# A change to a kernel

A Trainium2 kernel in raw Bass. Each change is traced through the code before it is run; then its result is given, and at the end why.

## The inputs

The reference program's inputs, by name, type and shape:

~~~text
x: float32 [4, 512, 512]
fside_BxSxS_0: float32 [4, 512, 512]
cond_512: float32 [4, 128]
L0_cond_w: float32 [512]
L0_cond_u: float32 [512]
L0_attn_Wq: float32 [512, 512]
L0_attn_Wk: float32 [512, 512]
L0_attn_Wv: float32 [512, 512]
L0_attn_Wg: float32 [512, 512]
L0_attn_Wo: float32 [512, 512]
L0_attn_gamma: float32 [512]
L0_attn_beta: float32 [512]
L0_cond2_w: float32 [512]
L0_cond2_u: float32 [512]
L0_ffn_gate_weight: float32 [16, 512]
L0_ffn_e_score_correction_bias: float32 [16]
L0_ffn_gate_proj: float32 [16, 352, 512]
L0_ffn_up_proj: float32 [16, 352, 512]
L0_ffn_down_proj: float32 [16, 512, 352]
L0_ffn_shared_gate_w: float32 [704, 512]
L0_ffn_shared_up_w: float32 [704, 512]
L0_ffn_shared_down_w: float32 [512, 704]
L1_cond_w: float32 [512]
L1_cond_u: float32 [512]
L1_attn_W_in: float32 [2192, 512]
L1_attn_W_theta: float32 [32, 512]
L1_attn_W_lambda: float32 [16, 512]
L1_attn_W_out: float32 [512, 1024]
L1_attn_B_bias: float32 [1, 64]
L1_attn_C_bias: float32 [1, 64]
L1_attn_A_log: float32 [16]
L1_attn_D_param: float32 [16]
L1_attn_dt_bias: float32 [16]
L1_cond2_w: float32 [512]
L1_cond2_u: float32 [512]
L1_ffn_gate_w: float32 [2048, 512]
L1_ffn_up_w: float32 [2048, 512]
L1_ffn_down_w: float32 [512, 2048]
~~~

## The kernel

This version passes the check below. Parts that the changes do not touch are left out, as marked.

~~~python
from contextlib import ExitStack
import concourse.bass as bass
from concourse import mybir
import numpy as np
F32 = mybir.dt.float32
F32R = mybir.dt.float32r
BF16 = mybir.dt.bfloat16
U32 = mybir.dt.uint32
ALU = mybir.AluOpType
ACT = mybir.ActivationFunctionType
AX = mybir.AxisListType
P = 128
NB, T, D = 4, 512, 512
NC = D // P
NT = T // P
# ... lines 16 to 21 stand in the diff
GUW, DW = 2 * NC * P, D
TOPK = 6
SLOTS = 256
NTL = (NB * T * TOPK + NE * (SLOTS - 1)) // SLOTS
CAP = NB * T
# ... lines 27 to 37 left out
    def __init__(self, sem, per, unit=1, before=0):
        self.sem, self.per, self.unit, self.before = sem, per, unit, before
    def at(self, b, k):
        return (b * self.per + k + self.before) * self.unit
def constant_table():
    parts = {}
    eye = np.eye(P)
    parts["ident"] = eye
    parts["ones"] = np.ones((P, P))
    parts["avg_d"] = np.full((P, P), 1.0 / D)
    parts["shift"] = np.eye(P, k=1)
# ... lines 49 to 58 stand in the diff
        rope[m, m + SN // 2] = 1.0
    parts["rope"] = rope
    parts["avg_n"] = np.full((P, SN), 1.0 / SN)
    parts["avg_h"] = np.full((P, SN), 1.0 / SH)
    parts["tri"] = np.triu(np.ones((P, P)))
    parts["low16"] = np.tile(np.tril(np.ones((NE, NE)), -1).reshape(1, -1), (P, 1))
    parts["low4"] = np.tile(np.tril(np.ones((4, 4)), -1).reshape(1, -1), (P, 1))
    expert = np.arange(NE)
    parts["ebase"] = np.tile(expert * CAP - 1.0, (P, 1))
    parts["eidx"] = np.tile(expert, (P, 1))
    parts["cidx"] = np.tile(np.arange(TOPK), (P, 1))
    parts["jidx"] = np.tile(np.arange(NTL), (P, 1))
    parts["tokid"] = np.arange(NB * NT) * P + np.arange(P)[:, None]
    parts["eps"] = np.tile(np.array([[1e-5, 1.1920929e-07, 1.0, 0.0]]), (P, 1))
    at, n = {}, 0
    for k, v in parts.items():
        at[k] = (n, v.shape[1])
        n += v.shape[1]
    return at, np.concatenate(list(parts.values()), 1).astype(np.float32)
def value_selectors():
    selv = np.zeros((P, GK, HPC, GK), np.float32)
    for h in range(HPC):
        for v in range(GK):
            selv[h * GK + v, v, h, :] = 1.0
    return selv.reshape(P, -1)
def expert_rows():
    sel = np.zeros((3, NE, NE * EI), np.float32)
    for e in range(NE):
        sel[:, e, e * EI:(e + 1) * EI] = 1.0
    return sel.reshape(3 * NE, -1)
# ... lines 89 to 94 stand in the diff
    d_gu = nc.dram_tensor("scratch_gu", [NE, P, 2 * NC, EI], F32, kind="Internal").ap()
    d_ids = nc.dram_tensor("scratch_ids", [NE * CAP, 1], U, kind="Internal").ap()
    d_y = nc.dram_tensor("scratch_y", [NTL * SLOTS, D], F32, kind="Internal").ap()
    ctx = ExitStack()
    with ctx:
        def sb(name, cols, parts=P):
            return ctx.enter_context(nc.sbuf_tensor("sb_" + name, [parts, cols], F32))
        def ev(name, per, unit=1, before=0):
            return Event(ctx.enter_context(nc.semaphore(name)), per, unit, before)
        def series(name, steps, once=False):
            sem = ctx.enter_context(nc.semaphore(name))
            return [Event(sem, 0 if once else steps, 1, i) for i in range(steps)]
        banks = [ctx.enter_context(nc.psum_tensor(f"bank{i}", [P, 512], F32)) for i in range(8)]
        def bank(i, rows=P):
            return banks[i][0:rows, :]
        passed = ctx.enter_context(nc.semaphore("passed"))
        def hold(eng):
            eng.sem_inc(passed, 1)
        const = sb("const", ctab.shape[1])
        def cst(name, rows=P):
            a, n = cat[name]
            return const[0:rows, a:a + n]
        eps_ln, eps_rms, one = (const[:, cat["eps"][0] + i:cat["eps"][0] + i + 1] for i in range(3))
        xT = sb("xT", NC * T)
        hT = sb("hT", NC * T)
# ... lines 120 to 122 left out
        def carve(n, parts=P):
            pos[0] += n
            return small[0:parts, pos[0] - n:pos[0]]
        wu = carve(LAYERS * 2 * NC)
# ... lines 127 to 133 left out
        gb = carve(2 * NC)
        gate_bias = carve(NE)
        comb = carve(NT * NE)
        gwT = carve(NC * NE)
# ... lines 138 to 153 left out
        NTK = NT * TOPK
# ... lines 155 to 159 left out
        tile_tab = comb.bitcast(U), gwT.bitcast(U)
        WCOLS = 17408
        work = sb("work", WCOLS)
        def w(a, n, parts=P):
            assert a + n <= WCOLS, (a, n)
            return work[0:parts, a:a + n]
# ... lines 166 to 176 stand in the diff
        setup_pe, wo_beta = series("setup_pe", 2, once=True)
        setup_act, wo_scaled = series("setup_act", 2, once=True)
# ... lines 179 to 198 left out
        prep_a = ev("prep_a", 0)
        prep_q = ev("prep_q", 0)
# ... lines 201 to 217 stand in the diff
        h1_ready, m_mask, m_slot = series("row_dve", 3)
        ln_cent = ev("ln_cent", NC)
# ... lines 220 to 298 left out
        def ch(ap, c):
            return ap[:, c * T:(c + 1) * T]
        def r3(ap, n):
            return ap.rearrange("p (a n) -> p a n", n=n)
# ... lines 303 to 324 stand in the diff
        zeros = inter[1][:, 0:NE * CAP // P]
        ekp, eup = (R[2][:, i * 1024:(i + 1) * 1024] for i in range(2))
        nf2, nb2 = (R[3][:, i * 1024:(i + 1) * 1024] for i in range(2))
        fmin_e, fmin_u = small2[:, 4 * T:5 * T], w(16896, T)
        fch = [big[:, 11264 + s * T:11264 + (s + 1) * T] for s in range(2)]
        egu = [w(a, 2 * NC * EC * P).rearrange("p (a o) -> p a o", o=EC * P) for a in (10240, 0, 3584)]
        edn = [w(a, EC * D) for a in (13312, 6656, 8192)]
        hg = [r3(big[:, a:a + 2 * D], D) for a in (768, 9408)]
        yo = [w(14848 + s * 1024, 1024) for s in range(2)]
        xt = [r3(xT[:, s * 1024:(s + 1) * 1024], SLOTS) for s in range(2)]
        einter = [hT[:, s * 768:(s + 1) * 768] for s in range(2)]
        esg = big[:, 0:768]
        NIN, NQV = 4, 3
# ... lines 338 to 406 left out
        block = ctx.enter_context(nc.Block())
# ... lines 408 to 419 stand in the diff
                    sp.wait_ge(r_done.sem, r_done.at(m - 2, 1))
                sp.dma_start(fch[m % 2], A["fT"][b][c]).then_inc(ld_f[m % 2].sem, 16)
            def lay_out(e):
                n = 0
                while n < EI:
                    t, at = divmod(ST * P + e * EI + n, P)
                    k = min(P - at, EI - n)
                    src = A["moe_w"][t][:, 0:GUW].rearrange("p (a o) -> p a o", o=P)[:, :, at:at + k]
                    sp.dma_start(d_gu[e][:, :, n:n + k], src).then_inc(relaid.sem, 16)
                    n += k
            pieces = sum((ST * P + (e + 1) * EI - 1) // P - (ST * P + e * EI) // P + 1 for e in range(NE))
# ... lines 431 to 441 stand in the diff
                b, _, c = pair_of(m)
                sp.wait_ge(r_done.sem, r_done.at(m, 1))
                for g in range(2):
                    sp.dma_start(d_r[b, g][:, c, :], ch(R[g], c)).then_inc(st_r[m % 2].sem, 16)
            def load_prep(i):
                if i >= NIN:
                    sp.wait_ge(prep_q.sem, i - NIN + 1)
                sp.dma_start(pin[i % NIN], A["w_fq"][i] if i < NFQ else A["w_mx"][i - NFQ])\
                  .then_inc(prep_ld[i % NIN].sem, 16)
            def store_prep(i):
                s = i % 2
                sp.wait_ge(prep_c.sem, i + 1)
                if i < NFQ:
                    dst = scratch_fq[i // 4][:, :, (i % 4) * P:(i % 4 + 1) * P]
                else:
                    k = i - NFQ
                    dst = scratch_mx[k // 12][(k // 4) % 3][:, :, (k % 4) * P:(k % 4 + 1) * P]
                sp.dma_start(dst, r3(pt_[s], P)).then_inc(prep_st[s].sem, 16)
# ... lines 460 to 488 left out
            for b in range(NB):
                if b + 1 < NB:
                    if b:
                        sp.wait_ge(st_x1.sem, st_x1.at(b - 1, 1))
                    sp.dma_start(r3(X1[(b + 1) % 2], T), A["xT"][b + 1]).then_inc(ld_x.sem, 16)
                m0 = NC * (b + 1)
# ... lines 495 to 503 stand in the diff
                    sp.dma_start(d_h[b * T + t * P:b * T + (t + 1) * P, :], hrow[t % 2])\
# ... lines 505 to 551 left out
            for b in range(NB):
# ... lines 553 to 564 left out
                for ib in range(FB):
# ... lines 566 to 568 left out
                    elif ib == 1:
# ... lines 570 to 577 left out
            sp.dma_start(out[NB - 1], r3(X2[(NB - 1) % 2][:, :], T)).then_inc(stored.sem, 16)
# ... lines 579 to 641 stand in the diff
                for k in range(NC):
                    pe.wait_ge(ln_cent.sem, ln_cent.at(b, k + 1))
                    for oc in range(NC):
                        mm = pe.matmul(bank(OB[oc]), wo[:, k, oc * P:(oc + 1) * P], ch(yT, k),
# ... lines 646 to 648 left out
                    if k == 0:
                        for q in range(NC):
                            pe.wait_ge(ln_sq.sem, ln_sq.at(b, q + 1))
                            mm = pe.matmul(bank(6), cst("avg_d"), ch(ysq, q), start=(q == 0), stop=(q == NC - 1))
                        mm.then_inc(ln_var.sem, 1)
            def route_and_share(b):
# ... lines 655 to 675 left out
                for j in range(ST):
                    for which, event, free in ((0, m_gate, m_silu), (1, m_up, m_prod)):
                        if j:
                            pe.wait_ge(free.sem, free.at(b, j))
                        for k in range(NC):
                            a = (which * NC + k) * P
                            mm = pe.matmul(bank(4 + which), shw[j][:, a:a + P], ch(h1, k),
                                           start=(k == 0), stop=(k == NC - 1))
                        mm.then_inc(event.sem, 1)
                    if j == 1:
                        pe.wait_ge(m_mask.sem, m_mask.at(b, 1))
                        pe.matmul(bank(7)[:, 64:128], cst("tri"), rk[:, 448:512], start=True, stop=True)
                        pe.matmul(bank(7)[:, 128:192], cst("ones"), rk[:, 448:512], start=True, stop=True)\
                          .then_inc(m_pref.sem, 1)
# ... lines 690 to 706 stand in the diff
                for c in range(NC):
# ... lines 708 to 711 left out
            def expert_x(j):
                pe.wait_ge(e_rows[j % 2].sem, 32 * (j // 2 + 1))
                for s in range(2):
                    if j:
                        pe.wait_ge(e_xt.sem, e_xt.at(j - 1, s + 1))
                    for c in range(NC):
                        mm = pe.transpose(bank(XB[s])[:, c * P:(c + 1) * P], hg[j % 2][:, s, c * P:(c + 1) * P], idn)
# ... lines 719 to 776 left out
            for b in range(NB):
# ... lines 778 to 788 left out
                for i in range(NT * 4):
                    k, m = i // 4, (2, 3, 0, 1)[i % 4]
                    if i == 2:
# ... lines 792 to 797 left out
                        pe.matmul(bank(5, SN), cst("avg_h", SH), dtt, start=True, stop=True).then_inc(s_dtavg.sem, 1)
# ... lines 799 to 973 left out
        def ratio_exps(act, m, second):
# ... lines 975 to 977 left out
            else:
                act.wait_ge(r_min.sem, r_min.at(m, 1))
                act.activation(ekp[:, T:2 * T], fmin_e, ACT.Exp)
# ... lines 981 to 990 stand in the diff
            act.activation(dec0, dec0, ACT.Exp, scale=-1.0).then_inc(setup_act.sem, 1)
# ... lines 992 to 998 stand in the diff
                for n in steps:
                    if n % 3 == 0:
# ... lines 1001 to 1033 stand in the diff
                act.wait_ge(ln_var.sem, ln_var.at(b, 1))
                act.activation(sdv, bank(6), ACT.Sqrt, bias=eps_ln).then_inc(ln_sd.sem, 1)
                for c in range(NC):
                    act.wait_ge(x1a.sem, x1a.at(b, c + 1))
                    act.activation(ch(h1, c), ch(X1[b % 2], c), ACT.Sigmoid).then_inc(sig1.sem, 1)
                act.wait_ge(m_logit.sem, m_logit.at(b, 1))
                act.activation(comb, bank(7)[:, 0:NT * NE], ACT.Sigmoid).then_inc(m_score.sem, 1)
                for t in range(NT):
# ... lines 1042 to 1044 left out
                    act.activation(hrow[t % 2], bank(4 + t % 2), ACT.Copy).then_inc(m_hrow.sem, 1)
# ... lines 1046 to 1074 left out
            def expert_y(j):
                for s in range(2):
# ... lines 1077 to 1081 left out
                    act.activation(yo[j % 2][:, s * D:(s + 1) * D], bank(s), ACT.Copy).then_inc(e_y.sem, 1)
            expert_xt(0)
            for j in range(NTL):
# ... lines 1085 to 1097 left out
                for i in prep_tiles(j - 1):
# ... lines 1099 to 1101 left out
                    act.activation(pt_[i % 2], bank(7), ACT.Copy).then_inc(prep_c.sem, 1)
# ... lines 1103 to 1105 left out
            def sigmoid2(b, k):
                act.wait_ge(x2_ready.sem, x2_ready.at(b, k + 1))
                act.activation(tile_of(hT, k), tile_of(X2[b % 2], k), ACT.Sigmoid).then_inc(sig2.sem, 1)
            for k in range(NT):
                sigmoid2(0, k)
            for b in range(NB):
                act.wait_ge(s_proj.sem, s_proj.at(b, 1))
                act.activation(vt, bank(2)[64:64 + SH, :], ACT.Copy).then_inc(s_raw.sem, 1)
# ... lines 1114 to 1117 left out
                act.activation(lamt, bank(2)[96:96 + SH, :], ACT.Sigmoid).then_inc(s_th.sem, 1)
# ... lines 1119 to 1148 left out
                def normalise(k):
                    act.wait_ge(s_yr.sem, s_yr.at(b, k + 1))
                    act.activation(Yt[k % 2], Yt[k % 2], ACT.Copy, scale=ss[:, 2:3]).then_inc(s_yn.sem, 1)
# ... lines 1152 to 1156 left out
                for k in range(NT):
# ... lines 1158 to 1168 left out
                    act.activation(ss[:, 1:2], ss[:, 0:1], ACT.Sqrt, bias=eps_rms, scale=1.0 / DI).then_inc(s_yss.sem, 1)
                normalise(NT - 1)
                y_evacuate(NT - 1)
                for k in range(NT):
                    act.wait_ge(x3_ready.sem, x3_ready.at(b, k + 1))
                    act.activation(tile_of(hT, k), tile_of(X2[b % 2], k), ACT.Sigmoid).then_inc(sig3.sem, 1)
                for i in range(FB * NT + 1):
                    if b + 1 < NB and i >= 8 and i % 2 == 0 and i < 16:
                        sigmoid2(b + 1, (i - 8) // 2)
                    if i < NT:
                        act.wait_ge(f_tq.sem, f_tq.at(b, i + 1))
                        act.activation(xqT[:, :, i * P:(i + 1) * P], r3(bank(6), P), ACT.Copy).then_inc(f_xT.sem, 1)
# ... lines 1181 to 1185 left out
                    if i:
# ... lines 1187 to 1189 left out
                            act.wait_ge(f_down.sem, f_down.at(b, ib - 1))
                        act.activation(hqT[ib % 2][:, :, t * P:(t + 1) * P], r3(bank(6), P), ACT.Copy)\
# ... lines 1192 to 1210 stand in the diff
                for i in range(NTK):
                    tk = b * NT + i // TOPK
# ... lines 1213 to 1216 left out
            for j in range(NTL):
# ... lines 1218 to 1220 left out
                elif j:
# ... lines 1222 to 1269 left out
        def _(dve):
            tt, ts, stt = dve.tensor_tensor, dve.tensor_scalar, dve.scalar_tensor_tensor
            def bcast(ap, n):
                return ap.unsqueeze(2).to_broadcast([ap.shape[0], ap.shape[1], n])
# ... lines 1274 to 1311 left out
            def ratio_step(r):
# ... lines 1313 to 1316 left out
                if step % 3 == 0:
                    done = r_exp if step == 0 else r_exp2
                    dve.wait_ge(done.sem, done.at(m, 1))
# ... lines 1320 to 1323 left out
                    for a in range(2):
                        src = ekp[:, a * T:(a + 1) * T]
# ... lines 1326 to 1352 left out
            def gate0(b):
                for c in range(NC):
                    dve.wait_ge(sig0.sem, sig0.at(b, c + 1))
                    q = tt(ch(hT, c), ch(hT, c), ch(R[0], c), ALU.mult)
                q.then_inc(h0_ready.sem, 1)
            ratio_start(0)
            for r in range(24):
                if r == 21:
# ... lines 1361 to 1382 stand in the diff
                dve.wait_ge(ln_sd.sem, ln_sd.at(b, 1))
# ... lines 1384 to 1386 left out
                for oc in range(NC):
                    dve.wait_ge(o_done.sem, o_done.at(b, oc + 1))
                    tt(ch(ysq, oc), bank(OB[oc]), sdv, ALU.mult)
                    dve.drain()
                    stt(out=ch(x, oc), in0=ch(ysq, oc), scalar=wob[:, oc:oc + 1], in1=ch(x, oc),
# ... lines 1392 to 1397 left out
            def route(b):
                sc = comb
                sfc, pr, grp, gcm, grk = rk[:, 64:128], rk[:, 128:224], rk[:, 224:240], rk[:, 240:304], rk[:, 304:320]
                gcm2, rnk, wsum, mask = rk[:, 320:384], rk[:, 384:448], rk[:, 512:520], rk[:, 448:512]
# ... lines 1402 to 1412 left out
                def ranks(val, n, c1, c2, low, rank):
                    v3 = r3(val, n)
                    others = v3.unsqueeze(2).to_broadcast([P, NT, n, n])
                    own = v3.unsqueeze(3).to_broadcast([P, NT, n, n])
# ... lines 1417 to 1433 left out
                ts(mask, rnk, TOPK - 0.5, None, ALU.is_lt).then_inc(m_mask.sem, 1)
# ... lines 1435 to 1457 left out
            def place(b):
# ... lines 1459 to 1469 left out
                dst = sel_slot[:, b * NTK:(b + 1) * NTK]
# ... lines 1471 to 1474 left out
                dve.tensor_copy(slot_u[b % 2], dst).then_inc(m_slot.sem, 1)
                dve.drain()
            def tile_tables():
# ... lines 1478 to 1505 left out
                NALL = NB * NTK
                dims = [P, NALL, NE]
                own, off, phys = rk[:, 1024:1024 + NALL * NE], rk[:, 512:512 + NALL], rk[:, 640:640 + NALL]
# ... lines 1509 to 1520 left out
            def pads(i):
                dve.memset(egu[i][:, :, EI:EC * P], 0.0)
                dve.memset(edn[i][:, 2 * D:3 * D], 0.0).then_inc(e_pad[i].sem, 1)
            for b in range(NB):
# ... lines 1525 to 1547 left out
                for oc in range(NC):
                    tt(ch(x, oc), ch(x, oc), bank(oc), ALU.add).then_inc(x1b.sem, 1)
# ... lines 1550 to 1557 left out
            def block_scales(i):
                dve.wait_ge(prep_ld[i % NIN].sem, 16 * (i // NIN + 1))
                src, amx = pin[i % NIN], pamx[i % NQV]
# ... lines 1561 to 1574 left out
            def round_blocks(i):
                v, m, amx = pv[i % NQV], pm[i % NQV], pamx[i % NQV]
                dve.wait_ge(prep_a.sem, i + 1)
                if i < NFQ:
# ... lines 1579 to 1582 left out
                    stt(out=r3(pq[i % 2], P), in0=r3(v, P), scalar=MAGIC, in1=bcast(amx[:, 4:8], P),
                        op0=ALU.subtract, op1=ALU.mult).then_inc(prep_q.sem, 1)
                else:
# ... lines 1586 to 1592 left out
                    tt(r3(pq[i % 2], QB), r3(v, QB), bcast(amx[:, 16:32], QB), ALU.mult).then_inc(prep_q.sem, 1)
# ... lines 1594 to 1610 left out
            def weigh(b, k):
# ... lines 1612 to 1623 left out
                dve.sem_inc(y_sum.sem, 1)
# ... lines 1625 to 1629 left out
            def gate2(b, k):
# ... lines 1631 to 1633 left out
                tt(tile_of(hT, k), tile_of(hT, k), tile_of(R[2], k), ALU.mult).then_inc(h2_ready.sem, 1)
# ... lines 1635 to 1641 left out
            for b in range(NB):
# ... lines 1643 to 1645 left out
                stt(out=nab, in0=vt, scalar=-1.0, in1=vt, op0=ALU.mult, op1=ALU.min).then_inc(s_v.sem, 1)
# ... lines 1647 to 1708 left out
                tt(r3(dend, SH), r3(csl, SH), tm[:, :, 2, :], ALU.subtract).then_inc(s_tmc.sem, 1)
# ... lines 1710 to 1717 left out
                for k in range(NT):
                    def differences(g):
# ... lines 1720 to 1722 left out
                        tt(r3(Md[:, g % 2, :], P), r3(bank(5 + g % 2), P),
                           bcast(tm[:, k, 2, g * 4:(g + 1) * 4], P), ALU.subtract).then_inc(s_diff.sem, 1)
# ... lines 1725 to 1775 left out
                for k in range(NT):
# ... lines 1777 to 1781 left out
                    tt(tile_of(hT, k), tile_of(hT, k), tile_of(R[3], k), ALU.mult).then_inc(h_tile.sem, 1)
# ... lines 1783 to 1811 left out
                for oc in range(NC):
                    x = ch(X2[b % 2], oc)
                    tt(x, x, bank(oc), ALU.add).then_inc(x4_ready.sem, 1)
# ... lines 1815 to 1860 left out
def kernel(**inputs):
# ... lines 1862 to 1865 left out
    A = {k: nc.dram_tensor(k, list(v.shape), F32, kind="ExternalInput").ap() for k, v in arrays.items()}
# ... lines 1867 to 1872 left out
~~~

## The check

Each version is built for the chip and then run in the instruction-level simulator with its race detector on. The run must end, and the outputs must be finite and agree with the reference within bounds. A version can fail by a data race, a semaphore race, a deadlock, NaN or inf, wrong values, a read of memory that it has not written, or a refusal by the build. The simulator fills memory that was never written with NaN and refuses most reads of bytes that still belong to an earlier tile.

## Change 1, to the kernel above

~~~diff
--- before.py
+++ after.py
@@ -16,6 +16,7 @@
 LAYERS = 4
 GH, GK = 16, 32
 HPC = P // GK
+NL, NLM = 7, 4
 NE, EI, NSH = 16, 352, 2
 ST = -(-NSH * EI // P)
 MT = ST + NE * EI // P
@@ -49,10 +50,12 @@
     edge = np.zeros((P, P))
     edge[P - 1, 0] = 1.0
     parts["edge"] = edge
-    red = np.zeros((P, 15, HPC))
-    for h in range(HPC):
-        red[h * GK:(h + 1) * GK, 7, h] = 1.0
-    parts["red"] = red.reshape(P, -1)
+    head = np.arange(P) // GK
+    parts["own_head"] = (head[:, None] == head).astype(np.float32)
+    for i in range(NLM):
+        row, at, size = np.arange(P), np.arange(P // 2), 1 << i
+        parts[f"pairs{i}"] = ((row[:, None] // (2 * size) == at // size) &
+                              (row[:, None] % (2 * size) < size)).astype(np.float32)
     rope = np.zeros((P, SN))
     for m in range(SN // 2):
         rope[m + SN // 2, m] = -1.0
@@ -89,6 +92,8 @@
 def build(nc, A, out, scratch_fq, scratch_mx):
     cat, ctab = constant_table()
     U = mybir.dt.uint32
+    d_wo = nc.dram_tensor("scratch_wo", [P, NC * D], F32, kind="Internal").ap()
+    d_gb = nc.dram_tensor("scratch_gb", [P, 2 * NC], F32, kind="Internal").ap()
     d_x = nc.dram_tensor("scratch_x", [NB, P, NC, T], F32, kind="Internal").ap()
     d_h = nc.dram_tensor("scratch_h", [NB * T, D], F32, kind="Internal").ap()
     d_r = nc.dram_tensor("scratch_r", [NB, 2, P, NC, T], F32, kind="Internal").ap()
@@ -166,11 +171,10 @@
         RCOLS = 12288
         parts = sb("parts", RCOLS)
         big = parts[:, :]
-        vparts = ctx.enter_context(nc.sbuf_tensor("sb_vparts", [P, 4 * T], F32R))
-        selv_r = ctx.enter_context(nc.sbuf_tensor("sb_selv_r", [P, GK * P], F32R))
+        gla = sb("gla", 5632)
         small2 = sb("small2", 2 * T + 3 * T)
         ld_const = ev("ld_const", 0, 16)
-        ld_selv = ev("ld_selv", 0, 16)
+        by_head = ev("by_head", 0, 16)
         ld_shared = ev("ld_shared", 0, 16)
         ld_x = ev("ld_x", 1, 16)
         st_x1 = ev("st_x1", 1, 16)
@@ -201,17 +205,24 @@
         prep_t = ev("prep_t", 0)
         prep_c = ev("prep_c", 0)
         prep_st = [ev(f"prep_st{i}", 0, 16) for i in range(2)]
-        ld_gw = ev("ld_gw", NC, 16)
-        g_proj = ev("g_proj", NC)
-        g_evac = ev("g_evac", NC)
-        g_vlo = ev("g_vlo", NC)
-        NS = NC * GK
-        g_bc = ev("g_bc", NS)
-        g_scan = ev("g_scan", NS)
-        g_prod = ev("g_prod", NS, 1, 1)
-        NG = GK // 4
-        g_red = ev("g_red", NC * NG)
-        y_evac = ev("y_evac", NC, 1, 1)
+        NU = NB * NC
+        ld_gw = ev("ld_gw", 4, 16)
+        g_proj = ev("g_proj", 4)
+        g_evac = ev("g_evac", 4)
+        g_pool = ev("g_pool", 2)
+        g_qe = ev("g_qe", 1)
+        g_s = ev("g_s", NL)
+        g_upd = ev("g_upd", NL)
+        g_mrg = ev("g_mrg", NLM)
+        g_rect = ev("g_rect", NL - NLM)
+        g_kt = ev("g_kt", 1)
+        g_ktm = ev("g_ktm", 1)
+        g_kv = ev("g_kv", 1)
+        g_sbd = ev("g_sbd", 1)
+        g_d = ev("g_d", 1)
+        g_dv = ev("g_dv", 1)
+        g_y = ev("g_y", 1)
+        y_evac = ev("y_evac", 1)
         ld_wo = ev("ld_wo", 0, 16)
         ln_mean, ln_var, m_logit, m_pref = series("row_pe", 4)
         ln_sd, m_score = series("row_act", 2)
@@ -303,22 +314,28 @@
         def tile_of(x, k):
             return x[:, 0:NC * T].rearrange("p (c t) -> p c t", c=NC)[:, :, k * P:(k + 1) * P]
         gw = w(0, 4 * NC * P).rearrange("p (m c o) -> p m c o", m=4, c=NC)
-        qg, kg, ag = [[w(a + i * T, T) for a in (2048, 10240)] for i in range(3)]
-        NSB, NPB = 3, 6
+        qS, kS, aS = [[w(a + i * T, T) for i in range(2)] for a in (2048, 3072, 4096)]
+        qa, tots = w(5120, T), w(5632, T)
+        tot, at = [], 0
+        for i in range(1, NL + 1):
+            tot.append(tots[:, at:at + (T >> i)])
+            at += T >> i
+        qe = [gla[:, i * 2048:(i + 1) * 2048] for i in range(2)]
+        qk, dv, qc = gla[:, 4096:4608], gla[:, 4608:5120], gla[:, 5120:5504]
+        Am = [w(6144, 2048), big[:, 0:2048]]
+        Vt = [w(10240 + i * T, T) for i in range(2)]
+        ktm, Sbd = w(11264, 3 * P), w(11648, 3 * P)
+        PIECES = (3, 1, 0, 2)
         OB = (1, 2, 3, 7)
-        Sb = [w(3584 + s * T, T) for s in range(NSB)]
-        Pb = [w(5120 + s * T, T) for s in range(NPB)]
         yT = w(8192, NC * T)
         h1 = yT
         ysq = w(10240, NC * T)
         sdv = w(12288, T)
         wo = w(12800, NC * D).rearrange("p (c o) -> p c o", c=NC)
-        PB0, PB = (6, 5, 4, 7), (0, 1, 2, 3)
-        vhi, vlo = [[vparts[:, (2 * s + i) * T:(2 * s + i + 1) * T] for s in range(2)] for i in range(2)]
+        PB0 = (6, 5, 4, 7)
         X1 = [xT[:, :], w(14848, NC * T)]
         rk = w(3584, 3 * 1024)
         hrow = [w(6656 + s * 512, 512) for s in range(2)]
-        selv_raw = w(3584, GK * P)
         shw = [big[:, 2048 + j * (GUW + DW):2048 + (j + 1) * (GUW + DW)] for j in range(ST)]
         sgt = [small2[:, s * T:(s + 1) * T] for s in range(2)]
         inter = [small2[:, (2 + s) * T:(3 + s) * T] for s in range(2)]
@@ -408,12 +425,19 @@
         @block.sync
         def _(sp):
             for dst, src in ((const[:, :], A["consts"]), (condT, A["condT"]),
-                             (wu, A["wu"]), (gb, A["gb"]), (gwT, A["gwT"]),
+                             (wu, A["wu"]), (gwT, A["gwT"]),
                              (gate_bias, A["gate_bias"].rearrange("(a n) -> a n", a=1).to_broadcast([P, NE])),
                              (bcb, A["bc_bias"]), (alog, A["A_log"].rearrange("(a n) -> a n", n=1)),
                              (dtb, A["dt_bias"].rearrange("(a n) -> a n", n=1)),
                              (Dbc, A["D_param"].rearrange("(a n) -> a n", a=1).to_broadcast([P, SH]))):
                 sp.dma_start(dst, src).then_inc(ld_const.sem, 16)
+            for h in range(HPC):
+                for dst, src in ((d_wo, A["wo"].rearrange("p c o -> p (c o)")), (d_gb, A["gb"])):
+                    sp.dma_start(dst[h * GK:(h + 1) * GK].rearrange("(g j) n -> g j n", j=4),
+                                 src.rearrange("(j g h) n -> h g j n", j=4, h=HPC)[h]).then_inc(by_head.sem, 16)
+            def load_piece(c, i):
+                m = PIECES[i]
+                sp.dma_start(gw[:, m, :, :], A["w_qkvg"][c][:, m, :, :]).then_inc(ld_gw.sem, 16)
             def load_f(m):
                 b, _, c = pair_of(m)
                 if m >= 2:
@@ -431,11 +455,13 @@
             load_f(0)
             load_f(1)
             sp.dma_start(r3(X1[0], T), A["xT"][0]).then_inc(ld_x.sem, 16)
-            sp.dma_start(gw, A["w_qkvg"][0]).then_inc(ld_gw.sem, 16)
-            sp.dma_start(selv_raw, A["selv"]).then_inc(ld_selv.sem, 16)
-            sp.dma_start(wo, A["wo"]).then_inc(ld_wo.sem, 16)
+            for i in range(4):
+                load_piece(0, i)
             for j in range(ST):
                 sp.dma_start(shw[j], A["moe_w"][j]).then_inc(ld_shared.sem, 16)
+            sp.wait_ge(by_head.sem, 16 * 2 * HPC)
+            sp.dma_start(wo, d_wo.rearrange("p (c o) -> p c o", c=NC)).then_inc(ld_wo.sem, 16)
+            sp.dma_start(gb, d_gb).then_inc(ld_wo.sem, 16)
             load_f(2)
             load_f(3)
             def store_r(m):
@@ -495,9 +521,11 @@
                 load_f(m0)
                 load_f(m0 + 1)
                 for c in range(1, NC + 1):
-                    sp.wait_ge(g_proj.sem, g_proj.at(b, c))
-                    if b * NC + c < NB * NC:
-                        sp.dma_start(gw, A["w_qkvg"][c % NC]).then_inc(ld_gw.sem, 16)
+                    u = b * NC + c
+                    for i in range(4):
+                        sp.wait_ge(g_proj.sem, g_proj.at(u - 1, i + 1))
+                        if u < NU:
+                            load_piece(c % NC, i)
                     lay_out(b * NC + c - 1)
                 for t in range(NT):
                     sp.wait_ge(m_hrow.sem, m_hrow.at(b, t + 1))
@@ -579,63 +607,121 @@
             sp.wait_ge(stored.sem, 16 * NB)
         @block.tensor
         def _(pe):
-            pe.wait_ge(ld_const.sem, 16 * 10)
+            pe.wait_ge(ld_const.sem, 16 * 9)
             idn = cst("ident")
             pe.matmul(bank(0)[:, 0:NB], cst("ones"), condT, start=True, stop=True).then_inc(setup_pe.sem, 1)
-            def project(banks_of, m, k):
-                return pe.matmul(bank(banks_of[m]), gw[:, m, k, :], ch(hT, k), start=(k == 0), stop=(k == NC - 1))
+            def project(u, i):
+                c, m = u % NC, PIECES[i]
+                if c and i == 0:
+                    pe.wait_ge(ld_gw.sem, ld_gw.at(u, 4))
+                if c and i >= 2:
+                    pe.wait_ge(g_evac.sem, g_evac.at(u, i - 1))
+                elif c > 1:
+                    pe.wait_ge(g_evac.sem, g_evac.at(u - 1, i + 3))
+                dst = bank(i % 2 if c else PB0[m])
+                for n in range(NT if m == 2 else 1):
+                    for k in range(NC):
+                        if m == 2:
+                            mm = pe.matmul(dst[:, n * P:(n + 1) * P], ch(hT, k)[:, n * P:(n + 1) * P], gw[:, m, k, :],
+                                           start=(k == 0), stop=(k == NC - 1))
+                        else:
+                            mm = pe.matmul(dst, gw[:, m, k, :], ch(hT, k), start=(k == 0), stop=(k == NC - 1))
+                mm.then_inc(g_proj.sem, 1)
+            def scores(u, i):
+                if i:
+                    pe.wait_ge(g_upd.sem, g_upd.at(u, i))
+                else:
+                    pe.wait_ge(g_qe.sem, g_qe.at(u, 1))
+                if i >= 2:
+                    done, k = (g_mrg, i - 1) if i - 2 < NLM else (g_rect, i - 1 - NLM)
+                    pe.wait_ge(done.sem, done.at(u, k))
+                elif u % NC == 0:
+                    pe.wait_ge(g_evac.sem, g_evac.at(u, 4))
+                else:
+                    pe.wait_ge(g_rect.sem, g_rect.at(u - 1, i + 2))
+                size, first = 1 << i, 2 + (u * NL + i) % 2 * 2
+                late = qe[u % 2].rearrange("p (h k n a l) -> p h k n a l", h=HPC, k=NT, a=2, l=size)
+                for k in range(NT):
+                    dst = bank(first + k // 2)[:, k % 2 * 256:k % 2 * 256 + 256]
+                    mm = pe.matmul(dst.rearrange("p (h n l) -> p h n l", h=HPC, l=size), kS[u % 2][:, k * P:(k + 1) * P],
+                                   late[:, :, k, :, 1, :], start=True, stop=True)
+                mm.then_inc(g_s.sem, 1)
+            def key_transposes(u):
+                pe.wait_ge(g_upd.sem, g_upd.at(u, NL))
+                pe.wait_ge(g_dv.sem, g_dv.at(u, 1))
+                for k in range(NT - 1):
+                    mm = pe.transpose(bank(7)[:, k * P:(k + 1) * P], kS[u % 2][:, k * P:(k + 1) * P], idn)
+                mm.then_inc(g_kt.sem, 1)
+            def states(u):
+                pe.wait_ge(g_ktm.sem, g_ktm.at(u, 1))
+                for k in range(NT - 1):
+                    mm = pe.matmul(bank(7)[:, k * P:(k + 1) * P], ktm[:, k * P:(k + 1) * P],
+                                   Vt[u % 2][:, k * P:(k + 1) * P], start=True, stop=True)
+                mm.then_inc(g_kv.sem, 1)
+            def same_step(u):
+                pe.wait_ge(g_pool.sem, g_pool.at(u, 2))
+                if u % NC:
+                    pe.wait_ge(g_sbd.sem, g_sbd.at(u - 1, 1))
+                for k in range(NT):
+                    mm = pe.matmul(bank(7)[:, 384 + k * HPC:384 + (k + 1) * HPC], qk[:, k * P:(k + 1) * P],
+                                   cst("own_head")[:, ::GK], start=True, stop=True)
+                mm.then_inc(g_d.sem, 1)
+            def values(u, blocks):
+                if 0 in blocks:
+                    pe.wait_ge(g_rect.sem, g_rect.at(u, NL - NLM))
+                    pe.wait_ge(g_mrg.sem, g_mrg.at(u, NLM))
+                    if u:
+                        pe.wait_ge(y_evac.sem, y_evac.at(u - 1, 1))
+                for k in blocks:
+                    for h in range(HPC):
+                        a = k * P + h * GK
+                        pe.matmul(bank(6)[h * GK:(h + 1) * GK, k * P:(k + 1) * P], Vt[u % 2][:, a:a + GK],
+                                  Am[u % 2][:, (k * HPC + h) * P:(k * HPC + h + 1) * P], start=(k == 0), stop=False)
+            def values_end(u):
+                for k in range(NT):
+                    pe.matmul(bank(6)[:, k * P:(k + 1) * P], dv[:, k * P:(k + 1) * P], idn, start=False, stop=False)
+                pe.wait_ge(g_sbd.sem, g_sbd.at(u, 1))
+                for k in range(NT - 1):
+                    mm = pe.matmul(bank(6)[:, (k + 1) * P:(k + 2) * P], Sbd[:, k * P:(k + 1) * P],
+                                   qc[:, k * P:(k + 1) * P], start=False, stop=(k == NT - 2))
+                mm.then_inc(g_y.sem, 1)
             def chunk(b, c):
                 u = b * NC + c
-                pe.wait_ge(g_evac.sem, u + 1)
-                pe.wait_ge(g_vlo.sem, u + 1)
-                hold(pe)
-                if c < NC - 1:
-                    pe.wait_ge(ld_gw.sem, (u + 2) * 16)
-                    hold(pe)
-                for v in range(GK):
-                    if v >= 3:
-                        pe.wait_ge(g_scan.sem, u * GK + v - 2)
-                    elif c:
-                        pe.wait_ge(g_scan.sem, u * GK)
-                    selv = selv_r[:, v * P:(v + 1) * P]
-                    pe.matmul(bank(5 + v % 3), selv, vhi[c % 2], start=True, stop=False)
-                    pe.matmul(bank(5 + v % 3), selv, vlo[c % 2], start=False, stop=True).then_inc(g_bc.sem, 1)
-                    if c < NC - 1 and v % 3 < 2 and v < 24:
-                        n = v // 3 * 2 + v % 3
-                        mm = project(PB, n // NC, n % NC)
-                        if n == 4 * NC - 1:
-                            mm.then_inc(g_proj.sem, 1)
-                    if v >= 6 and v % 4 == 2:
-                        reduce_group(b, c, v // 4 - 1)
-                    if c and v == 2:
-                        reduce_group(b, c - 1, NG - 1)
-                    if c == NC - 1 and v in (8, 10, 12):
-                        k = (v - 8) // 2
-                        pe.matmul(bank(0), cst("avg_d"), ch(yT, k), start=(k == 0), stop=False)
-                    if b == 0 and c == NC - 1 and v in (16, 18, 20, 22):
-                        if v == 16:
-                            pe.wait_ge(ld_wo.sem, 16)
-                        oc = (v - 16) // 2
+                for i in range(NL):
+                    scores(u, i)
+                    if i == 0 and c:
+                        key_transposes(u - 1)
+                    if i == 1 and c:
+                        states(u - 1)
+                    if i < 3 and c < NC - 1:
+                        project(u + 1, i)
+                    if i == 3:
+                        same_step(u)
+                    if i in (3, 4) and c:
+                        values(u - 1, range(2 * i - 6, 2 * i - 4))
+                    if i == 4 and c:
+                        values_end(u - 1)
+                    if i == 5 and c < NC - 1:
+                        project(u + 1, 3)
+                    if b == 0 and c == NC - 1 and i < NC:
+                        if i == 0:
+                            pe.wait_ge(ld_wo.sem, 32)
+                            pe.wait_ge(g_evac.sem, g_evac.at(u, 4))
                         for k in range(NC):
-                            mm = pe.matmul(bank(1)[:, oc:oc + 1], wo[:, k, oc * P:(oc + 1) * P],
+                            mm = pe.matmul(bank(1)[:, i:i + 1], wo[:, k, i * P:(i + 1) * P],
                                            gb[:, NC + k:NC + k + 1], start=(k == 0), stop=(k == NC - 1))
-                        if v == 22:
+                        if i == NC - 1:
                             mm.then_inc(wo_beta.sem, 1)
                 if c == NC - 1:
-                    reduce_group(b, c, NG - 1)
-            def reduce_group(b, c, g):
-                u = b * NC + c
-                pe.wait_ge(g_prod.sem, u * GK + 4 * g + 5)
-                if g == 0:
-                    pe.wait_ge(y_evac.sem, u + 1)
-                    hold(pe)
-                red = cst("red")[:, (7 - g) * HPC:(15 - g) * HPC]
-                for j in range(4):
-                    mm = pe.matmul(bank(4)[32 * j:32 * j + 32, :], red, Pb[(c * GK + 4 * g + j) % NPB],
-                                   start=(g == 0), stop=(g == NG - 1))
-                mm.then_inc(g_red.sem, 1)
+                    pe.wait_ge(y_evac.sem, y_evac.at(u - 1, 1))
+                    for k in range(NC - 1):
+                        pe.matmul(bank(0), cst("avg_d"), ch(yT, k), start=(k == 0), stop=False)
+                    key_transposes(u)
+                    values(u, range(NT))
+                    states(u)
+                    values_end(u)
             def attention_out(b):
-                pe.wait_ge(y_evac.sem, y_evac.at(b, NC))
+                pe.wait_ge(y_evac.sem, y_evac.at(b * NC + NC - 1, 1))
                 pe.matmul(bank(0), cst("avg_d"), ch(yT, NC - 1), start=False, stop=True).then_inc(ln_mean.sem, 1)
                 if b == 0:
                     pe.wait_ge(wo_scaled.sem, wo_scaled.at(0, 1))
@@ -690,17 +776,14 @@
                     if j:
                         shared_down(j - 1)
                 shared_down(ST - 1)
-            pe.wait_ge(ld_gw.sem, 16)
             for b in range(NB):
                 pe.wait_ge(h0_ready.sem, b + 1)
+                pe.wait_ge(ld_gw.sem, ld_gw.at(b * NC, 4))
                 if b:
-                    pe.wait_ge(ld_gw.sem, ld_gw.at(b, 1))
                     pe.wait_ge(m_slot.sem, m_slot.at(b - 1, 1))
                     pe.wait_ge(m_prod.sem, m_prod.at(b - 1, ST))
-                for m in range(4):
-                    for k in range(NC):
-                        mm = project(PB0, m, k)
-                mm.then_inc(g_proj.sem, 1)
+                for i in range(4):
+                    project(b * NC, i)
                 if b:
                     pe.wait_ge(x1b.sem, x1b.at(b - 1, NC))
                     hold(pe)
@@ -981,10 +1064,9 @@
                 act.activation(eup[:, T:2 * T], fmin_u, ACT.Exp).then_inc(r_exp.sem, 1)
         @block.scalar
         def _(act):
-            act.sem_inc(y_evac.sem, 1)
             act.wait_ge(setup_pe.sem, setup_pe.at(0, 1))
             act.activation(tf, bank(0)[:, 0:NB], ACT.Sigmoid)
-            act.wait_ge(ld_const.sem, 16 * 10)
+            act.wait_ge(ld_const.sem, 16 * 9)
             act.activation(dec0.rearrange("p (l c) -> p l c", l=LAYERS), wu4[:, :, 0, :], ACT.Exp)
             act.activation(negA, alog, ACT.Exp)
             act.drain()
@@ -992,7 +1074,7 @@
             def sigmoids0(b):
                 act.wait_ge(ld_x.sem, 16 * (b + 1))
                 if b:
-                    act.wait_ge(g_proj.sem, g_proj.at(b - 1, NC))
+                    act.wait_ge(g_proj.sem, g_proj.at(b * NC - 1, 4))
                 for c in range(NC):
                     act.activation(ch(hT, c), ch(X1[b % 2], c), ACT.Sigmoid).then_inc(sig0.sem, 1)
             def exps(m, steps):
@@ -1001,33 +1083,77 @@
                         ratio_exps(act, m + n // 6, n % 6 == 3)
             exps(0, range(6))
             sigmoids0(0)
-            act.wait_ge(ld_selv.sem, 16)
-            for h in range(2):
-                act.activation(selv_r[:, h * 2048:(h + 1) * 2048], selv_raw[:, h * 2048:(h + 1) * 2048], ACT.Copy)
             exps(0, range(6, 24))
-            def evacuate(b, c):
-                s = c % 2
-                act.wait_ge(g_proj.sem, g_proj.at(b, c + 1))
-                if c >= 2:
-                    act.wait_ge(g_prod.sem, g_prod.at(b, (c - 1) * GK))
-                q, k, v, g = PB if c else PB0
-                act.activation(vhi[s], bank(v), ACT.Copy)
-                act.activation(ag[s], bank(g), ACT.Sigmoid)
-                act.activation(kg[s], bank(k), ACT.Copy)
-                act.activation(qg[s], bank(q), ACT.Copy, scale=float(GK) ** -0.5).then_inc(g_evac.sem, 1)
+            def evacuate(u, i):
+                c, m = u % NC, PIECES[i]
+                act.wait_ge(g_proj.sem, g_proj.at(u, i + 1))
+                if m == 0 and u >= 2:
+                    act.wait_ge(g_pool.sem, g_pool.at(u - 2, 2))
+                src = bank(i % 2 if c else PB0[m])
+                dst = (qS, kS, Vt, aS)[m][u % 2]
+                if m == 3:
+                    q = act.activation(dst, src, ACT.Sigmoid)
+                elif m == 0:
+                    q = act.activation(dst, src, ACT.Copy, scale=float(GK) ** -0.5)
+                else:
+                    q = act.activation(dst, src, ACT.Copy)
+                q.then_inc(g_evac.sem, 1)
+            def spread(u):
+                act.wait_ge(g_pool.sem, g_pool.at(u, 1))
+                for h in range(HPC):
+                    r = slice(h * GK, (h + 1) * GK)
+                    q = act.activation(qe[u % 2][r, h * T:(h + 1) * T], qa[r, :], ACT.Copy)
+                q.then_inc(g_qe.sem, 1)
+            def rectangles(u, i):
+                act.wait_ge(g_s.sem, g_s.at(u, i + 1))
+                if i == NLM:
+                    act.wait_ge(g_mrg.sem, g_mrg.at(u, NLM))
+                size, first = 1 << i, 2 + (u * NL + i) % 2 * 2
+                dst = Am[u % 2].rearrange("p (g n a l) -> p g n a l", g=16, a=2, l=size)
+                for half in range(2):
+                    src = bank(first + half).rearrange("p (g n l) -> p g n l", g=8, l=size)
+                    for n in range(P // 2 // size):
+                        r = slice(2 * size * n, 2 * size * n + size)
+                        q = act.activation(dst[r, 8 * half:8 * half + 8, n, 1, :], src[r, :, n, :], ACT.Copy)
+                q.then_inc(g_rect.sem, 1)
+            def carry_over(u):
+                act.wait_ge(g_upd.sem, g_upd.at(u, NL))
+                for h in range(HPC):
+                    r = slice(h * GK, (h + 1) * GK)
+                    act.activation(qc[r, :], qe[u % 2][r, h * T + P:(h + 1) * T], ACT.Copy)
+                act.wait_ge(g_kt.sem, g_kt.at(u, 1))
+                act.activation(ktm, bank(7)[:, 0:3 * P], ACT.Copy).then_inc(g_ktm.sem, 1)
+            def y_out(u):
+                act.wait_ge(g_y.sem, g_y.at(u, 1))
+                act.activation(ch(yT, u % NC), bank(6), ACT.Copy).then_inc(y_evac.sem, 1)
             for b in range(NB):
-                evacuate(b, 0)
+                for i in range(4):
+                    evacuate(b * NC, i)
+                spread(b * NC)
                 for c in range(NC):
+                    u = b * NC + c
+                    if c:
+                        carry_over(u - 1)
                     if c + 1 < NC:
-                        evacuate(b, c + 1)
+                        for i in range(3):
+                            evacuate(u + 1, i)
                     elif b == 0:
                         act.wait_ge(wo_beta.sem, wo_beta.at(0, 1))
                         act.activation(wob, bank(1)[:, 0:NC], ACT.Copy)
                         for k in range(NC):
                             q = act.activation(wo[:, k, :], wo[:, k, :], ACT.Copy, scale=gb[:, k:k + 1])
                         q.then_inc(wo_scaled.sem, 1)
-                    act.wait_ge(g_red.sem, g_red.at(b, (c + 1) * NG))
-                    act.activation(ch(yT, c), bank(4), ACT.Copy).then_inc(y_evac.sem, 1)
+                    rectangles(u, 4)
+                    if c:
+                        y_out(u - 1)
+                    if c + 1 < NC:
+                        spread(u + 1)
+                    rectangles(u, 5)
+                    if c + 1 < NC:
+                        evacuate(u + 1, 3)
+                    rectangles(u, 6)
+                carry_over(b * NC + NC - 1)
+                y_out(b * NC + NC - 1)
                 for c in range(NC):
                     act.wait_ge(ln_cent.sem, ln_cent.at(b, c + 1))
                     act.activation(ch(ysq, c), ch(yT, c), ACT.Square).then_inc(ln_sq.sem, 1)
@@ -1192,19 +1318,25 @@
                            .then_inc(f_hT.sem, 1)
         @block.gpsimd
         def _(pool):
-            pool.sem_inc(g_prod.sem, 1)
             pool.memset(zeros, 0.0)
+            for x in (qe[0], qe[1], Am[1]):
+                pool.memset(x, 0.0)
             pool.drain()
             pool.dma_start(d_ids.rearrange("(p n) o -> p (n o)", p=P), zeros.bitcast(U)).then_inc(ids_zero.sem, 16)
             for b in range(NB):
                 if b:
                     pool.wait_ge(st_h[0].sem, st_h[0].at(b - 1, 2))
                     pool.wait_ge(st_h[1].sem, st_h[1].at(b - 1, 2))
-                for i in range(NS):
-                    pool.wait_ge(g_scan.sem, g_scan.at(b, i + 1))
-                    if i >= NPB:
-                        pool.wait_ge(g_red.sem, g_red.at(b, (i - NPB) // 4 + 1))
-                    pool.tensor_tensor(Pb[i % NPB], Sb[i % NSB], qg[i // GK % 2], ALU.mult).then_inc(g_prod.sem, 1)
+                pool.memset(Am[0], 0.0)
+                pool.drain()
+                for u in range(b * NC, (b + 1) * NC):
+                    pool.wait_ge(g_evac.sem, g_evac.at(u, 3))
+                    if u:
+                        pool.wait_ge(g_qe.sem, g_qe.at(u - 1, 1))
+                    pool.tensor_tensor(qa, qS[u % 2], aS[u % 2], ALU.mult).then_inc(g_pool.sem, 1)
+                    if u:
+                        pool.wait_ge(g_d.sem, g_d.at(u - 1, 1))
+                    pool.tensor_tensor(qk, qS[u % 2], kS[u % 2], ALU.mult).then_inc(g_pool.sem, 1)
                 if b == 0:
                     pool.wait_ge(ids_zero.sem, 16)
                 pool.wait_ge(m_slot.sem, m_slot.at(b, 1))
@@ -1361,22 +1493,56 @@
                     gate0(0)
                 ratio_step(r)
             def attention(b):
-                def v_low(c):
-                    dve.wait_ge(g_evac.sem, g_evac.at(b, c + 1))
-                    tt(vlo[c % 2], bank((PB if c else PB0)[2]), vhi[c % 2].bitcast(F32), ALU.subtract)\
-                        .then_inc(g_vlo.sem, 1)
-                v_low(0)
-                for i in range(NS):
-                    c, s = i // GK, i % NSB
-                    if i % GK == GK - 2 and c + 1 < NC:
-                        v_low(c + 1)
-                    if i >= NSB:
-                        dve.wait_ge(g_prod.sem, g_prod.at(b, i - NSB + 1))
-                    dve.wait_ge(g_bc.sem, g_bc.at(b, i + 1))
-                    kv = bank(5 + i % GK % 3)
-                    tt(kv, kv, kg[c % 2], ALU.mult)
-                    dve.drain()
-                    dve.tensor_tensor_scan(Sb[s], ag[c % 2], kv, 0.0, ALU.mult, ALU.add).then_inc(g_scan.sem, 1)
+                def level(u, i):
+                    size = 1 << i
+                    now = tot[i - 1] if i else aS[u % 2]
+                    now2 = r3(now, 2)
+                    n = T // 2 // size
+                    dve.wait_ge(g_s.sem, g_s.at(u, i + 1))
+                    if i == 0:
+                        dve.wait_ge(g_pool.sem, g_pool.at(u, 2))
+                    late = qe[u % 2].rearrange("p (h n a l) -> p h n a l", h=HPC, a=2, l=size)[:, :, :, 1, :]
+                    tt(late, late, now2[:, :, 0].unsqueeze(1).unsqueeze(3).to_broadcast([P, HPC, n, size]), ALU.mult)
+                    early = kS[u % 2].rearrange("p (n a l) -> p n a l", a=2, l=size)[:, :, 0, :]
+                    tt(early, early, bcast(now2[:, :, 1], size), ALU.mult).then_inc(g_upd.sem, 1)
+                    tt(tot[i], now2[:, :, 0], now2[:, :, 1], ALU.mult)
+                    if i < NLM:
+                        if i == 0 and u >= 2:
+                            dve.wait_ge(g_y.sem, g_y.at(u - 2, 1))
+                        first = 2 + (u * NL + i) % 2 * 2
+                        dst = Am[u % 2].rearrange("p (g n a l) -> p g n a l", g=16, a=2, l=size)
+                        mask = cst(f"pairs{i}").bitcast(U32).rearrange("p (n l) -> p n l", l=size).unsqueeze(1)\
+                            .to_broadcast([P, 8, P // 2 // size, size])
+                        for half in range(2):
+                            q = dve.copy_predicated(dst[:, 8 * half:8 * half + 8, :, 1, :], mask,
+                                                    bank(first + half).rearrange("p (g n l) -> p g n l", g=8, l=size))
+                        q.then_inc(g_mrg.sem, 1)
+                    dve.drain()
+                def block_states(u):
+                    dve.wait_ge(g_kv.sem, g_kv.at(u, 1))
+                    own = cst("own_head").unsqueeze(1).to_broadcast([P, NT - 1, P])
+                    q = tt(r3(Sbd, P), r3(bank(7)[:, 0:3 * P], P), own, ALU.mult)
+                    for k in range(1, NT - 1):
+                        dve.drain()
+                        a, e = Sbd[:, (k - 1) * P:k * P], Sbd[:, k * P:(k + 1) * P]
+                        q = stt(out=e, in0=a, scalar=tot[NL - 1][:, k:k + 1], in1=e, op0=ALU.mult, op1=ALU.add)
+                    q.then_inc(g_sbd.sem, 1)
+                    dve.drain()
+                def same_step(u):
+                    dve.wait_ge(g_d.sem, g_d.at(u, 1))
+                    dve.wait_ge(g_evac.sem, g_evac.at(u, 4))
+                    if u:
+                        dve.wait_ge(g_y.sem, g_y.at(u - 1, 1))
+                    tt(r3(dv, GK), r3(Vt[u % 2], GK), bcast(bank(7)[:, 384:400], GK), ALU.mult).then_inc(g_dv.sem, 1)
+                for c in range(NC):
+                    u = b * NC + c
+                    for i in range(NL):
+                        level(u, i)
+                        if i == 2 and c:
+                            block_states(u - 1)
+                        if i == 5:
+                            same_step(u)
+                block_states(b * NC + NC - 1)
                 dve.wait_ge(ln_mean.sem, ln_mean.at(b, 1))
                 for c in range(NC):
                     tt(ch(yT, c), ch(yT, c), bank(0), ALU.subtract).then_inc(ln_cent.sem, 1)
~~~

### Trace

1. Hunks in order.
- Constants: `NL, NLM = 7, 4`; `red` (60 columns) becomes `own_head` (128) and four `pairs{i}` (64 each).
- DRAM: `d_wo`, `d_gb`. SBUF: `vparts` and `selv_r` out, `gla` in.
- Events: the scan events go, fourteen arrive; `y_evac` counts once per unit, without the initial increment.
- Buffers: `qS,kS,aS,qa,tots,Am,Vt,ktm,Sbd,qe,qk,dv,qc`.
- SP: nine constant loads, a by-head permutation of `wo` and `gb`, `gw` loaded in four pieces.
- PE, ACT, Pool, DVE: the scan becomes seven levels of blockwise scores on banks 2 to 5, values in bank 6, states in bank 7, projections in banks 0 and 1.

2. Space. Removed: 8192 + 16384 = 24576 B per partition. Added: 22528 + (384 - 60)·4 = 1296 B. The total shrinks. In `tots`, 256+128+64+32+16+8+4 = 508 of 512 columns. `Am[0]` is 6144..8192 and `yT` starts at 8192; `Vt` 10240..11264, `ktm` to 11648, `Sbd` to 12032, all below `sdv` at 12288.

3. Setup. The list without `gb` has nine entries, and PE and ACT wait for `16 * 9`. Any wait elsewhere in unprinted lines cannot be judged. Eight `by_head` DMAs give 128 = `16 * 2 * HPC` before SP reads `d_wo`. Both `ld_wo` loads are covered by the full total 32.

4. Does the row permutation fit? The old `reduce_group` put head h, value v=4g+j in row 32j+4g+h. The source pattern `(j g h)` names that row, and the destination `h*GK + (g j)` is row 32h+v. New outputs land at `bank(6)[h*GK:...]`, row 32h+v. They agree.

5. `gw` pieces. SP waits `g_proj.at(u - 1, i + 1)` and then overwrites that piece. PE waits only `ld_gw.at(u, 4)`, the full total (64u+64), and the next unit's loads start only after projections that follow this wait. No partial count decides anything.

6. Projection banks. For c=0 they are 7,5,6,4; afterwards `bank(i % 2)`. Piece i>=2 waits `g_evac.at(u, i-1)`, the evacuation of piece i-2. For c>1, piece 0 waits count 3 of the previous unit (piece 2, bank 0), piece 1 count 4 (bank 1). At c=1, for b>0, banks 0 and 1 were last shared-expert sums, closed by the retained `x1b` wait.

7. Score banks alternate with the parity of 7u+i. For i>=2 the wait is for level i-2: i=2 wants `g_mrg` 1, i=5 wants 4, i=6 wants `g_rect` 1. For c>0, i=0 wants rectangle count 2 of u-1 (level 5, index 7u-2), i=1 count 3 (7u-1). Parities match. At c=0 `g_evac.at(u, 4)` frees banks 4 and 5.

8. The arithmetic. `qa` is q·a. Level 0 multiplies late q·a by raw early k, the correct one-step decay. Later, late q takes the early total, early k the late total. After level 6 blocks are 128 tokens and `tot[6]` has four columns. `block_states(u-1)` runs after level 2 of u: is `tot[6]` overwritten? Only `tot[0..2]` are, so it holds. Its recurrence uses column k for block k, which is right. `same_step` supplies the diagonal from `qk`; DVE level 0 waits `g_pool.at(u, 2)` before altering `kS`.

9. `Am`. `pairs{i}` selects early rows of the same pair; rows 16 or more use aligned starts 0, 32, 64, 96. Could the DVE merge and ACT rectangle race on shared columns? `if i == NLM: act.wait_ge(g_mrg.sem, ...NLM)` orders them. Reuse by u+2 waits `g_y.at(u - 2, 1)`. Zeros come from Pool, ordered through `g_pool`. Does rebuilding `Am[0]` per b hit `rk` or `hrow`? Pool has waited `m_slot` of b-1 and both `st_h`.

10. Other buffers. `kS[u+1]` replaces u-1 after `carry_over(u-1)` waited `g_kt`; `aS` likewise after `g_upd.at(u-1, 7)`; `qS` by `g_pool.at(u - 2, 2)`. `Vt` piece 3 follows `y_out(u-1)`. `qe` is rewritten by `spread(u+1)` after `carry_over(u-1)`. `qc` and `ktm` follow `y_out(u-2)`. `dv` waits `g_y(u-1)`. `qa` waits `g_qe`, `qk` waits `g_d`. `Sbd` follows `g_kv(u-1)`, a PE increment after `values_end(u-2)`; the Trainium skill's tensor engine page says matmuls complete in program order.

11. Bank 7: transposes wait `g_dv`, states wait `g_ktm`, `same_step(u)` waits `g_sbd(u-1)`. Each reader is finished before the next PE write.

12. Bank 6 bits. Four `start=True` matmuls at k=0 write quadrants 0 to 3; the PSUM page says such a start clears the bank only in the quadrants written, so they do not clear each other. Blocks 1 to 3 find clear bits and overwrite; `dv` and `Sbd` then add. Columns 0..383 never see `stop=True`, but that flag has no observable effect on hardware by the same page. ACT reads after `g_y`.

13. Deadlock, middle unit u. PE reaches `values_end(u-1)` at i=4 needing `g_sbd(u-1)`, given by DVE after level 2, which needs `states(u-1)` at i=1, which needs ACT's `carry_over(u-1)` after PE's transposes at i=0. ACT's rectangle 4 needs scores 4 and precedes `y_out(u-1)`; PE needs rectangle 4 only for i=6. DVE `same_step(u)` follows level 5 and needs `g_y(u-1)`. No cycle. At u=3 ACT waits `wo_beta` from PE i=3, which needs nothing later from ACT. The last unit: transposes, values, states, end; closed by `carry_over` and `block_states`.

14. Operand legality. DVE patterns have three free dimensions, as the existing `ranks` patterns do; every DVE operation has at most one PSUM input; Pool touches only SBUF. `own_head[:, ::GK]` is a strided four-column moving operand.

15. Next stage. `ysq` overlays `Vt`, `ktm`, `Sbd`, but `ln_cent` follows the final `y_evac`. `attention_out` banks 1, 2, 3, 7 are freed by the same chain.

16. Weighing. No printed fault was found. The riskiest access is `Am[1]` in `big[:, 0:2048]`, whose other users in the printed lines are expert buffers of a later phase; its reuse is closed by `g_y.at(u - 2, 1)`. Unprinted users of that range or of `ld_const` are the residual risk. The forecast is a pass.

Verdict before the run: it passes the check (chance of passing: 79 in 100).

### Result

The version passed the check. It also gave the right result on a Trainium2 chip.

## Why change 1 passed

A near version failed with a data race:

~~~text
PsumBankConflict: PSUM bank conflict (core 0): PE WRITE(bank1) and the earlier Activation READ(bank1) both use PSUM bank 1, partitions 0-31, and nothing orders them: the earlier instruction is Activation instruction #104 and engine PE is only synchronized with Activation instructions through #103.
Prior Instruction I-13885 : ACT Activation wait:S[g_proj]>=16 out=[dt.float32@sb_work_set+10752:[[17408, 128], [1, 512]]] in=[dt.float32@bank1_set:[[512, 128], [1, 512]], 0, 1, 0] func=ActivationFunctionType.Copy  update:S[g_evac]++1
[cut]
~~~

From that version to this one:

~~~diff
--- before.py
+++ after.py
@@ -707,4 +707,5 @@
                         if i == 0:
                             pe.wait_ge(ld_wo.sem, 32)
+                            pe.wait_ge(g_evac.sem, g_evac.at(u, 4))
                         for k in range(NC):
                             mm = pe.matmul(bank(1)[:, i:i + 1], wo[:, k, i * P:(i + 1) * P],
@@ -1064,5 +1065,4 @@
         @block.scalar
         def _(act):
-            act.sem_inc(y_evac.sem, 1)
             act.wait_ge(setup_pe.sem, setup_pe.at(0, 1))
             act.activation(tf, bank(0)[:, 0:NB], ACT.Sigmoid)
~~~

The easiest place to break is PSUM bank 1 at unit u=3. `project(3, 3)` puts the value piece in `bank(i % 2)`, which is bank 1, and ACT's `evacuate(3, 3)` copies it to `Vt[1]`. In the same unit, at i=0, PE writes `bank(1)[:, i:i + 1]` for `wo_beta`.

By then PE has passed `scores(3, 0)` and `key_transposes(2)`. The wait among them that reaches furthest along ACT's queue, `g_rect.at(u - 1, i + 2)`, reaches level 5 of unit 2. ACT issues `evacuate(u + 1, 3)` just after that rectangle, so nothing covered the copy.

`pe.wait_ge(g_evac.sem, g_evac.at(u, 4))` waits for 3·4+4 = 16 evacuations, the last being this one. The near version lacked that line. It also kept `act.sem_inc(y_evac.sem, 1)`, which lets every `y_evac` wait pass one unit early; that is a second fault, which the message does not report. Its message names the pair: ACT waiting `S[g_proj]>=16`, reading bank 1 into column 10752 (10240+512, `Vt[1]`), against a PE write of bank 1, with PE synchronized one ACT instruction short.

The rule is in the PSUM page of the Trainium skill: two engines must not be in one bank and quadrant at once, whatever the address. The message reports that nothing orders these two accesses to one bank and quadrant, so nothing keeps them from breaching it. The near version on a chip: not run.

The trace in hindsight. The forecast was right. 

The trace did not weigh the deciding place. Step 6 followed bank 1 from projection to projection, and step 13 examined `wo_beta` only for deadlock; neither asked who reads bank 1 before `wo_beta` writes it. Step 16 named `Am[1]` as the riskiest access instead. Step 15's "freed by the same chain" is asserted without its waits. The pass settles the doubt of step 3 and step 16 about unprinted `ld_const` waits and users of `big[:, 0:2048]`, as far as the check's runs and the chip run show.

To carry over. When a change alternates PSUM banks between units, list every one-off matmul that borrows one of those banks, and find the wait that covers the last evacuation of that bank, not only the one before it on the evacuating engine's queue.
